# A change to a kernel

A Trainium2 kernel in raw Bass. Each change is traced through the code before it is run; then its result is given, and at the end why.

## The inputs

From the reference program:

~~~python
kernel_name = 'mk_adj_resnorm_d2_adj_r2_7364a3'
~~~

The reference program's inputs, by name, type and shape:

~~~text
x: float32 [16, 512, 512]
adj: float32 [16, 512, 512]
L0_gnn_Wq: float32 [512, 512]
L0_gnn_Wk: float32 [512, 512]
L0_gnn_Wv: float32 [512, 512]
L0_gnn_Wo: float32 [512, 512]
L1_gnn_router_w: float32 [512, 4]
L1_gnn_router_b: float32 [4]
L1_gnn_expert_w: float32 [4, 512, 512]
L1_gnn_bn_gamma: float32 [4, 512]
L1_gnn_bn_beta: float32 [4, 512]
~~~

## The kernel

This version passes the check below. Parts that the changes do not touch are left out, as marked.

~~~python
from contextlib import ExitStack
import concourse.bass as bass
from concourse import mybir
P = 128
F32 = mybir.dt.float32
F32R = mybir.dt.float32r
I32 = mybir.dt.int32
ALU = mybir.AluOpType
ACT = mybir.ActivationFunctionType
AX = mybir.AxisListType
EPS = 1e-5
HEADS = 16
HG = 4
LEAD = 12
EXP_LEAD = 10
TOTAL_UNITS = 2
DVE_TURNED = 3
TASKS = [
    ("V", 0), ("V", 1), ("V", 2), ("V", 3),
    ("K", 2), ("O-", 0), ("O-", 1), ("Q", 3), ("O-", 2), ("K", 3),
    ("O-", 3),
    ("Q+", 0), ("K+", 0), ("sum-", 0), ("S-", 0), ("route-", 0), ("S-", 1),
# ... lines 23 to 25 left out
COST = {"sum-": 0.7, "route-": 0.1}
HALF_SLOTS = [4, 4] * 2 + [3, 3] * 4 + [4, 0] + [3, 3] + [2, 1.5] + [3.3, 3.3] * 7
AHEAD = [("Q+", 0), ("K+", 0), ("Q+", 1), ("K+", 1), ("Q+", 2)]
SPLIT_SLOTS = {1: 0, 3: 1, 5: 2, 7: 3, 9: 4}
def build_gnn_layers(nc, x, xT, adj, adjT, wqT, wkT, wvT, woT, router_w, router_b, experts, gammaT, betaT, out):
    B, N, D = x.shape
    NT = N // P
    DT = D // P
    E = experts.shape[0]
    HD = D // HEADS
    GROUPS = HEADS // HG
    UNITS = GROUPS * NT
    STEPS = UNITS * HG
    PAIRS = UNITS // 2
    BN_OPS = 2 * DT
    HALF_SCALE = 0.5 * float(D) ** -0.5
    assert (N, D, E, HD, HG * HD) == (512, 512, 4, 32, P)
    def by_tile(w):
        return w.rearrange("(t p) n -> p t n", p=P)
    ctx = ExitStack()
    with ctx:
        def sb(name, shape, dt=F32):
            return ctx.enter_context(nc.sbuf_tensor(name, shape, dt))
        def pb(name):
            return ctx.enter_context(nc.psum_tensor(name, [P, 512], F32))
        def sem(name):
            return ctx.enter_context(nc.semaphore(name))
        qk_dram = nc.dram_tensor("qk_split", (2, GROUPS, P, 2, DT, P), F32, kind="Internal").ap()
        vo_dram = nc.dram_tensor("vo_split", (2, P, 2, DT, D), F32, kind="Internal").ap()
        ex_dram = nc.dram_tensor("expert_split", (E, P, 2, DT, D), F32, kind="Internal").ap()
        x1_dram = nc.dram_tensor("x1_kept", (B, NT, P, D), F32, kind="Internal").ap()
        mixed_dram = nc.dram_tensor("mixed_kept", (B, DT, P, N), F32, kind="Internal").ap()
        def overlaid(views, name, shape, dt=F32R):
            with ExitStack() as over:
                plain = [over.enter_context(nc.sbuf_tensor(f"{name}_{n}", [P, 4, 512], F32)) for n in range(views)]
            return [w[:, :, :] for w in plain], sb(name, shape, dt)
        qk_w_f, qk_w = overlaid(1, "qk_w", [P, 2, 2, DT, P])
        slot_a_f, slot_a = overlaid(2, "slot_a", [P, 2, DT, D])
# ... lines 64 to 83 left out
        small = sb("small", [P, 64])
        ones_r = sb("ones_r", [P, 1], F32R)
        eps_c = small[:, 1:2]
        rb, iota4 = small[:, 4:8], small[:, 8:12]
        ln_std, ln_rstd = small[:, 24:28], small[:, 28:32]
        score = small[0:E, 20:21]
        ln_var, ln_half = small[:, 12:16], small[:, 16:20]
        rt = small[:, 40:56].rearrange("p (a e) -> p a e", a=4)
        ln_mv = small[:, 56:64].rearrange("p (t s) -> p t s", s=2)
        nmax = sb("nmax", [P, 4, HG])
        rsum = sb("rsum", [P, 4, HG])
        total = sb("total", [P, 4, HG])
        live = small[:, 32:40].rearrange("p (a j) -> p a j", a=2)
        weight = sb("weight", [P, 2, HG, HD])
        spread = sb("spread", [P, 2 * P])
        ln_raw = sb("ln_raw", [P, NT, 6])
        chosen = sb("chosen", [P, B, E])
        pick = sb("pick", [P, 1], I32)
        s_bank = [pb("s_bank0"), pb("s_bank1")]
        t_bank = [pb("t_bank0"), pb("t_bank1")]
        p_bank = [pb("p_bank0"), pb("p_bank1")]
        o_bank = [pb("o_bank0"), pb("o_bank1")]
        pe = {k: sem("pe_" + k) for k in ("score", "turn", "pv", "Q", "K", "V", "O", "sum", "route", "S", "M")}
        act_pt = sem("act_pt"); act_exp = sem("act_exp"); act_ot = sem("act_ot")
        act_hi = {k: sem("act_hi_" + k) for k in "QKXS"}
        act_v = sem("act_v"); act_mixed = sem("act_mixed"); act_spread = sem("act_spread")
        act_xt = sem("act_xt"); act_at = sem("act_at")
        dve_logit = sem("dve_logit"); dve_total_done = sem("dve_total"); dve_pt = sem("dve_pt")
        dve_stat = sem("dve_stat"); dve_weight = sem("dve_weight"); dve_scaled = sem("dve_scaled")
        dve_lo = {k: sem("dve_lo_" + k) for k in "QKXS"}
        dve_ot = sem("dve_ot"); dve_y = sem("dve_y"); dve_ln = sem("dve_ln"); dve_pick = sem("dve_pick")
        dve_choice = sem("dve_choice"); dve_newton = sem("dve_newton"); dve_chain = sem("dve_chain")
        dve_x1 = sem("dve_x1"); dve_mean = sem("dve_mean"); dve_route = sem("dve_route")
        dve_bn = sem("dve_bn"); dve_xt = sem("dve_xt"); dve_split = sem("dve_split")
        pool_fold1 = sem("pool_fold1"); pool_halved = sem("pool_halved"); pool_fold2 = sem("pool_fold2"); pool_at = sem("pool_at")
        pool_const = sem("pool_const")
        ld_const = sem("ld_const"); ld_raw = sem("ld_raw"); st_split = sem("st_split")
        ld_qw = sem("ld_qw"); ld_kw = sem("ld_kw"); ld_wv = sem("ld_wv"); ld_wo = sem("ld_wo"); ld_ex = sem("ld_ex")
        ld_xt = sem("ld_xt"); ld_at = sem("ld_at"); ld_rw = sem("ld_rw"); ld_x = sem("ld_x")
        ld_adj = [sem(f"ld_adj{t}") for t in range(NT)]
        q_stacked = [sem(f"q_stacked{i}") for i in range(2)]
        k_stacked = [sem(f"k_stacked{i}") for i in range(2)]
        st_x1 = sem("st_x1"); st_mixed = sem("st_mixed")
        dve_count = sem("dve_count"); dve_bnorm = sem("dve_bnorm"); act_bnorm = sem("act_bnorm")
        f_load = [sem(f"f_load{i}") for i in range(B - 1)]
        f_store = sem("f_store")
        act_relu = sem("act_relu"); pool_affine = sem("pool_affine"); pe_back = sem("pe_back")
        dve_res = sem("dve_res"); dve_fmean = sem("dve_fmean"); act_square = sem("act_square")
        act_fstd = sem("act_fstd"); dve_frstd = sem("dve_frstd"); dve_out = sem("dve_out"); pool_out = sem("pool_out")
        passed_sp = sem("passed_sp"); passed_dve = sem("passed_dve")
        def wait(eng, s, b, per, more):
            if isinstance(b, int):
                if per * b + more > 0:
                    eng.wait_ge(s, per * b + more)
            else:
                assert per * 2 + more > 0
                eng.wait_ge(s, b * per + more)
                if eng.engine == mybir.EngineType.SP:
                    settle(eng)
        def settle(eng):
            eng.sem_inc(passed_sp if eng.engine == mybir.EngineType.SP else passed_dve, 1)
        def dram(ap, b, off):
            if isinstance(b, int):
                return ap[b + off]
            rest = " ".join(f"d{i}" for i in range(2, len(ap.shape)))
            return ap[bass.ds(b + off, 1)].rearrange(f"a d1 {rest} -> (a d1) {rest}")
        def present(name, has_prev, has_next, attends):
            if name.endswith("-"):
                return has_prev
            if name.endswith("+"):
                return has_next
            return attends
        EMPTIED = {0: -1, 5: 0, 7: 1, 8: 2, 9: 3, 11: 4, 13: 5, 15: 6}
        bank_of = {}
        for k, t in enumerate(TASKS):
            bank_of[t] = k % 2
        assert len(TASKS) % 2 == 0
        def done_by(b, task):
            name, i = task
            k = name[0] if name[0] in "QKVOSM" else name
            return {
                "Q": (dve_lo["Q"], GROUPS, (i if name == "Q" else GROUPS + i) + 1),
                "K": (dve_lo["K"], GROUPS, (i if name == "K" else GROUPS + i) + 1),
                "V": (act_v, NT, i + 1),
                "O": (dve_y, NT, i + 1 - NT),
                "sum-": (dve_mean, 1, 0),
                "route-": (dve_route, 4, 1 - 4),
                "S": (dve_lo["S"], NT, i + 1 - NT),
                "M": (act_mixed, DT, i + 1 - DT),
            }[k]
        order = TASKS
        def bank_user_before(task, kind, kind_before):
            at = order.index(task)
            for t in reversed(order[:at]):
                if bank_of[t] == bank_of[task] and present(t[0], *kind):
                    return t, 0
            if kind_before is not None:
                for t in reversed(order):
                    if bank_of[t] == bank_of[task] and present(t[0], *kind_before):
                        return t, 1
            return [t for t in AHEAD if bank_of[t] == bank_of[task]][-1], 1
        def wo_home(b):
            return slot_a if b < B else q_stack
        def adj_home(b):
            return slot_b if b < B else xt
        def x1_home(b):
            return x1 if b < B else adj_t
        def x1_lo_home(b):
            return x1_lo if b < B else v_lo
        def wait_bank(eng, b, task, kind, kind_before):
            t, back = bank_user_before(task, kind, kind_before)
            s, per, more = done_by(b, t)
            wait(eng, s, b, per, more - per * back)
        chunks = [(t, c) for t in TASKS for c in range(4)]
        step_chunks, done, allowed = [], 0.0, 0.0
        for step in range(STEPS):
            allowed += HALF_SLOTS[step // 2] / 2
            step_chunks.append([])
            while chunks and (done + 1e-6 < allowed or step == STEPS - 1):
                step_chunks[-1].append(chunks[0])
                done += COST.get(chunks.pop(0)[0][0], 1)
        def plan(u, kind):
            return [[c for c in step_chunks[HG * u + j] if present(c[0][0], *kind)] for j in range(HG)]
        def three_pass(eng, bank, lhs, rhs, kt, last):
            eng.matmul(bank, lhs(0), rhs(0), start=(kt == 0), stop=False)
            eng.matmul(bank, lhs(0), rhs(1), start=False, stop=False)
            return eng.matmul(bank, lhs(1), rhs(0), start=False, stop=last)
        def pe_chunk(eng, b, task, c, kind, kind_before):
            name, i = task
            bank = p_bank[bank_of[task]]
            if c == 0:
                wait_bank(eng, b, task, kind, kind_before)
            if name[0] in "QK":
                which = "QK".index(name[0])
                g = i if not name.endswith("+") else GROUPS + i
                if c == 0:
                    first = sum(t[0] == ("Q+", "K+")[which] for t in AHEAD)
                    wait(eng, (ld_qw, ld_kw)[which], b, GROUPS * 16, (g + 1 - first) * 16)
                    if i == 0:
                        wait(eng, dve_xt, b, DT, 2 * DT)
                        wait(eng, act_xt, b, DT, 2 * DT)
                mm = three_pass(eng, bank[:, :], lambda h: qk_w[:, which, h, c, :], lambda h: xt[:, h, c, :],
                                c, c == DT - 1)
            elif name == "V":
                if c == 0 and i == 0:
                    wait(eng, ld_wv, b, 16, 0)
                    if b == 0:
                        eng.wait_ge(dve_split, 6)
                mm = three_pass(eng, bank[:, :], lambda h: xt[:, h, c, i * P:(i + 1) * P],
                                lambda h: slot_b[:, h, c, :], c, c == DT - 1)
            elif name == "O-":
                if c == 0 and i == 0:
                    wait(eng, ld_wo, b, 16, 0)
                    wait(eng, dve_ot, b, PAIRS, 0)
                mm = three_pass(eng, bank[:, :], lambda h: ot[:, h, c, i * P:(i + 1) * P],
                                lambda h: wo_home(b)[:, h, c, :], c, c == DT - 1)
            elif name == "sum-":
                wait(eng, dve_lo["X"], b, NT, c + 1 - NT)
                for part in (x1t, x1_lo_home(b)):
                    mm = eng.matmul(bank[:, :], ones_r[:, :].to_broadcast([P, P]), part[:, c, :],
                                    start=(c == 0 and part is x1t), stop=(c == NT - 1 and part is not x1t))
            elif name == "route-":
                if c == 0:
                    wait(eng, dve_mean, b, 1, 0)
                    mm = eng.matmul(bank[:, 0:E], score.to_broadcast([E, P]), ident[0:E, 0:E], start=True, stop=True)
                    mm.then_inc(pe["route"], 1)
            elif name == "S-":
                if c == 0 and i == 0:
                    wait(eng, pool_at, b, NT, 0)
                mm = three_pass(eng, bank[:, :], lambda h: (x1t, x1_lo_home(b))[h][:, c, i * P:(i + 1) * P],
                                lambda h: adj_home(b)[:, h, c, :], c, c == NT - 1)
            else:
                if c == 0 and i == 0:
                    wait(eng, dve_lo["S"], b, DT, 0)
                    wait(eng, ld_ex, b, 16, 0)
                mm = three_pass(eng, bank[:, :], lambda h: slot_a[:, h, c, i * P:(i + 1) * P],
                                lambda h: sup[:, h, c, :], c, c == DT - 1)
            if c == 3 and name != "route-":
                mm.then_inc(pe[name.rstrip("+-")], 1)
        def wait_stacked(eng, which, b, g):
            wait(eng, (q_stacked, k_stacked)[which][g % 2], b, GROUPS // 2 * 256, (g // 2 + 1) * 256)
        def pe_scores(eng, b, r):
            u, j = divmod(r, HG)
            g, t = divmod(u, NT)
            if j == 0 and t == 0:
                wait_stacked(eng, 0, b, g)
                wait_stacked(eng, 1, b, g)
            wait(eng, dve_logit, b, STEPS, r - 1)
            eng.matmul(s_bank[r % 2][:, :], q_stack[:, g % 2, j, t * P:(t + 1) * P], k_stack[:, g % 2, j, :],
                       start=True, stop=True).then_inc(pe["score"], 1)
        def wait_turned(eng, b, r):
            u, j = divmod(r, HG)
            if j == DVE_TURNED:
                wait(eng, dve_pt, b, UNITS, u + 1)
            else:
                wait(eng, act_pt, b, (HG - 1) * UNITS, (HG - 1) * u + j + 1 - (j > DVE_TURNED))
        def pe_turn(eng, b, r):
            u, j = divmod(r, HG)
            wait(eng, act_exp, b, STEPS, r + 1)
            wait_turned(eng, b, r - 2)
            for m in range(NT):
                mm = eng.transpose(t_bank[r % 2][:, m * P:(m + 1) * P],
                                   att[:, u % 4, j, m * P:(m + 1) * P], ident[:, :])
            mm.then_inc(pe["turn"], 1)
        def pe_pv(eng, b, pair):
            g, bank = (pair % PAIRS) // 2, o_bank[pair % 2]
            wait(eng, dve_scaled, b, PAIRS, pair - 1)
            wait(eng, dve_weight, b, PAIRS, pair + 1)
            for half in range(2):
                eng.transpose(bank[:, (2 + half) * P:(3 + half) * P],
                              weight[:, half, :, :].rearrange("p j d -> p (j d)"), ident[:, :])
            wait(eng, act_pt, b, (HG - 1) * UNITS, (HG - 1) * 2 * (pair + 1))
            wait(eng, dve_pt, b, UNITS, 2 * (pair + 1))
            if pair >= 0:
                wait(eng, act_v, b, NT, NT)
            for m in range(NT):
                for j in range(HG):
                    head = g * HG + j
                    mm = eng.matmul(bank[j * HD:(j + 1) * HD, 0:2 * P],
                                    v[:, m, head * HD:(head + 1) * HD], pt[:, j, m, :],
                                    start=(m == 0), stop=(m == NT - 1), tile_position=(0, j * HD))
            mm.then_inc(pe["pv"], 1)
        def pe_slot(eng, b, u, kind, kind_before):
            has_prev, has_next, attends = kind
            work = plan(u, kind) if u >= 0 else [[]] * HG
            for j in range(HG):
                r = HG * u + j
                closes = j == 0 and u >= 0 and u % 2 == 0 and (attends if u else has_prev)
                turns = attends and r >= 0
                if turns:
                    pe_turn(eng, b, r)
                if (attends and r + LEAD < STEPS) or (has_next and r + LEAD >= STEPS):
                    pe_scores(eng, b, r + LEAD)
                for task, c in work[j]:
                    pe_chunk(eng, b, task, c, kind, kind_before)
                if closes:
                    pe_pv(eng, b, u // 2 - 1)
        def act_task(eng, b, task, kind):
            name, i = task
            bank = p_bank[bank_of[task]]
            if name[0] in "QK":
                which = "QK".index(name[0])
                g = i if not name.endswith("+") else GROUPS + i
                wait(eng, pe[name[0]], b, GROUPS, g + 1)
                wait_stacked(eng, which, b, g - 1)
                eng.activation(qk_t[:, which, 0, :], bank[:, :], ACT.Copy,
                               scale=HALF_SCALE if which == 0 else 1.0).then_inc(act_hi[name[0]], 1)
            elif name == "V":
                wait(eng, pe["V"], b, NT, i + 1)
                if i == 0:
                    wait(eng, pe["pv"], b, PAIRS, 0)
                eng.activation(v[:, i, :], bank[:, :], ACT.Copy).then_inc(act_v, 1)
            elif name == "S-":
                wait(eng, pe["S"], b, NT, i + 1 - NT)
                if i == 0:
                    wait(eng, pe["M"], b, DT, -DT)
                    if isinstance(b, int) and b == 1:
                        eng.wait_ge(st_split, 16 * SPLIT_STORES)
                eng.activation(sup[:, 0, i, :], bank[:, :], ACT.Copy).then_inc(act_hi["S"], 1)
            elif name == "M-":
                wait(eng, pe["M"], b, DT, i + 1 - DT)
                if i == 0 and b == B:
                    wait(eng, st_mixed, b, 16 * DT, -16 * DT)
                    wait(eng, dve_bn, b, BN_OPS, -BN_OPS)
                eng.activation(x1[:, i, :], bank[:, :], ACT.Copy).then_inc(act_mixed, 1)
        def act_exp_step(eng, b, r):
            u, j = divmod(r, HG)
            wait(eng, dve_logit, b, STEPS, r + 1)
            wait(eng, pool_fold1, b, STEPS, r + 1)
            eng.activation(att[:, u % 4, j, :], att[:, u % 4, j, :], ACT.Exp, bias=nmax[:, u % 4, j:j + 1],
                           scale=-1.0, accum_out=rsum[:, u % 4, j:j + 1]).then_inc(act_exp, 1)
        def act_spread_out(eng, b, pair):
            wait(eng, pe["pv"], b, PAIRS, pair + 1)
            wait(eng, dve_ot, b, PAIRS, pair)
            eng.activation(spread[:, :], o_bank[pair % 2][:, 2 * P:4 * P], ACT.Copy).then_inc(act_spread, 1)
        def act_ot_hi(eng, b, pair):
            g, half = divmod(pair % PAIRS, 2)
            wait(eng, dve_scaled, b, PAIRS, pair + 1)
            if pair == 0:
                wait(eng, pe["O"], b, NT, 2 - NT)
            elif pair == 1:
                wait(eng, pe["O"], b, NT, 0)
            eng.activation(ot[:, 0, g, half * 256:half * 256 + 256], spread[:, :], ACT.Copy).then_inc(act_ot, 1)
        def act_slot(eng, b, u, kind, kind_before):
            has_prev, has_next, attends = kind
            work = plan(u, kind) if u >= 0 else [[]] * HG
            for j in range(HG):
                if u == 7 and has_prev:
                    wait(eng, dve_x1, b, NT, j + 1 - NT)
                    wait(eng, pe["S"], b, DT, -DT)
                    eng.activation(x1t[:, j, :], x1_home(b)[:, j, :], ACT.Copy).then_inc(act_hi["X"], 1)
                if u == 2 and has_prev and attends:
                    if j == 0:
                        wait(eng, pe["V"], b, NT, NT)
                        wait(eng, ld_at, b, 16, 0)
                    eng.activation(slot_b[:, 0, j, :], stage[:, j, :], ACT.Copy).then_inc(act_at, 1)
                if u == 13 and attends and not has_next:
                    if j == 0:
                        wait(eng, pe["V"], b, NT, NT)
                        wait(eng, pe["Q"], b, GROUPS, GROUPS)
                        wait(eng, pe["K"], b, GROUPS, GROUPS)
                        wait(eng, ld_at, b, 16, 16)
                    eng.activation(xt[:, 0, j, :], stage[:, j, :], ACT.Copy).then_inc(act_at, 1)
# ... lines 387 to 393 left out
                e = r + EXP_LEAD
                exps = e >= 0 and ((attends and e < STEPS) or (has_next and e >= STEPS))
                behind_pv = u % 2 == 0 and j == 0
                if exps and behind_pv:
                    act_exp_step(eng, b, e)
                if attends and r >= 0 and j != DVE_TURNED:
                    wait(eng, pe["turn"], b, STEPS, r + 1)
                    if behind_pv:
                        wait(eng, pe["pv"], b, PAIRS, u // 2)
                    eng.activation(pt[:, j, :, (u % 2) * P:(u % 2 + 1) * P],
                                   t_bank[r % 2][:, :].rearrange("p (m n) -> p m n", m=NT),
                                   ACT.Copy).then_inc(act_pt, 1)
                if exps and not behind_pv:
                    act_exp_step(eng, b, e)
                for task, c in work[j]:
# ... lines 409 to 415 left out
        def dve_logits(eng, b, r):
            u, j = divmod(r, HG)
            t = u % NT
            wait(eng, pe["score"], b, STEPS, r + 1)
            if j == 0:
                if u % UNITS < NT:
                    wait(eng, ld_adj[t], b, 16, 16 * (1 + u // UNITS))
                wait(eng, pe["turn"], b, STEPS, 4 * (u - 4) + 4)
            if not isinstance(b, int):
                settle(eng)
            eng.tensor_tensor_reduce(out=att[:, u % 4, j, :], in0=s_bank[r % 2][:, :], in1=adj_t[:, t, :],
                                     scale=-2.0, scalar=3.0e38, op0=ALU.add, op1=ALU.min,
                                     accum_out=nmax[:, u % 4, j:j + 1]).then_inc(dve_logit, 1)
        def dve_turned(eng, b, r):
            u, j = divmod(r, HG)
            wait(eng, pe["turn"], b, STEPS, r + 1)
            wait(eng, pe["pv"], b, PAIRS, u // 2)
            eng.tensor_copy(pt[:, j, :, (u % 2) * P:(u % 2 + 1) * P],
                            t_bank[r % 2][:, :].rearrange("p (m n) -> p m n", m=NT)).then_inc(dve_pt, 1)
        def dve_total(eng, b, u):
            wait(eng, pool_fold2, b, STEPS, HG * (u + 1))
            eng.tensor_reduce(total[:, u % 4, :], fold2[:, u % 2, :, :], AX.X, ALU.add).then_inc(dve_total_done, 1)
        def dve_weights(eng, b, pair):
            at = slice(2 * pair % 4, 2 * pair % 4 + 2)
            wait(eng, dve_total_done, b, UNITS, 2 * pair + 2)
            wait(eng, dve_logit, b, STEPS, 2 * HG * (pair + 1))
            wait(eng, act_exp, b, STEPS, 2 * HG * (pair + 1))
            eng.scalar_tensor_tensor(out=live[:, :, :], in0=total[:, at, :], scalar=0.0, in1=nmax[:, at, :],
                                     op0=ALU.not_equal, op1=ALU.logical_or).then_inc(dve_stat, 1)
            eng.reciprocal(rsum[:, at, :], rsum[:, at, :]).then_inc(dve_stat, 1)
            wait(eng, dve_stat, b, 2 * PAIRS, 2 * (pair + 1))
            wait(eng, pe["pv"], b, PAIRS, pair)
            eng.tensor_tensor(weight[:, :, :, :],
                              rsum[:, at, :].rearrange("p a (j o) -> p a j o", o=1).to_broadcast([P, 2, HG, HD]),
                              live[:, :, :].rearrange("p a (j o) -> p a j o", o=1).to_broadcast([P, 2, HG, HD]),
                              ALU.mult).then_inc(dve_weight, 1)
        def dve_scale(eng, b, pair):
            wait(eng, act_spread, b, PAIRS, pair + 1)
            eng.tensor_tensor(spread[:, :], o_bank[pair % 2][:, 0:256], spread[:, :], ALU.mult).then_inc(dve_scaled, 1)
        def dve_rstd(eng, b):
            n = 13
            count = [0]
            def link(ins):
                count[0] += 1
                ins.then_inc(dve_newton, 1)
                wait(eng, dve_newton, b, n, count[0] - n)
            wait(eng, dve_ln, b, 8, 0)
            link(eng.tensor_scalar(ln_var, ln_mv[:, :, 1], EPS, None, ALU.add))
            link(eng.tensor_scalar(ln_half.bitcast(I32), ln_var.bitcast(I32), 1, None, ALU.logical_shift_right))
            link(eng.tensor_copy(ln_std, ln_half.bitcast(I32)))
            link(eng.tensor_scalar(ln_rstd.bitcast(I32), ln_std, -1.0, float(0x5f3759df), ALU.mult, ALU.add))
            for _ in range(3):
                link(eng.scalar_tensor_tensor(out=ln_half, in0=ln_var, scalar=-0.5, in1=ln_rstd, op0=ALU.mult,
                                              op1=ALU.mult))
                link(eng.tensor_tensor(ln_half, ln_half, ln_rstd, ALU.mult))
                link(eng.scalar_tensor_tensor(out=ln_rstd, in0=ln_half, scalar=1.5, in1=ln_rstd, op0=ALU.add,
                                              op1=ALU.mult))
            assert count[0] == n
        def dve_low(eng, dst, src, hi, scale=1.0):
            if scale == 1.0:
                return eng.tensor_tensor(dst, src, hi.bitcast(F32), ALU.subtract)
            return eng.scalar_tensor_tensor(out=dst, in0=src, scalar=scale, in1=hi.bitcast(F32), op0=ALU.mult,
                                            op1=ALU.subtract)
        def dve_task(eng, b, task, kind):
            name, i = task
            bank = p_bank[bank_of[task]]
            if name[0] in "QK":
                which = "QK".index(name[0])
                g = i if not name.endswith("+") else GROUPS + i
                wait(eng, act_hi[name[0]], b, GROUPS, g + 1)
                dve_low(eng, qk_t[:, which, 1, :], bank[:, :], qk_t[:, which, 0, :],
                        HALF_SCALE if which == 0 else 1.0).then_inc(dve_lo[name[0]], 1)
            elif name == "O-":
                wait(eng, pe["O"], b, NT, i + 1 - NT)
                wait(eng, ld_x, b, 16, 0)
                eng.tensor_tensor(x1_home(b)[:, i, :], bank[:, :], x1_home(b)[:, i, :], ALU.add).then_inc(dve_y, 1)
                wait(eng, dve_y, b, NT, i + 1 - NT)
                eng.bn_stats(ln_raw[:, i, :], x1_home(b)[:, i, :]).then_inc(dve_ln, 1)
                wait(eng, dve_ln, b, 8, 2 * i + 1 - 8)
                settle(eng)
                eng.bn_aggr(ln_mv[:, i, :], ln_raw[:, i, :]).then_inc(dve_ln, 1)
            elif name == "sum-":
                wait(eng, pe["sum"], b, 1, 0)
                wait(eng, ld_rw, b, 16, 0)
                eng.tensor_tensor_reduce(out=bank[0:E, :], in0=bank[0:E, :], in1=stage[0:E, 0, :], scale=1.0 / N, scalar=0.0,
                                         op0=ALU.mult, op1=ALU.add, accum_out=score).then_inc(dve_mean, 1)
            elif name == "route-":
                wait(eng, pe["route"], b, 1, 0)
                eng.tensor_tensor(rt[:, 0, :], bank[:, 0:E], rb[:, :], ALU.add).then_inc(dve_route, 1)
                wait(eng, dve_route, b, 4, -3)
                eng.tensor_reduce(rt[:, 1, 0:1], rt[:, 0, :], AX.X, ALU.max).then_inc(dve_route, 1)
                wait(eng, dve_route, b, 4, -2)
                eng.tensor_scalar(rt[:, 2, :], rt[:, 0, :], rt[:, 1, 0:1], -float(E), ALU.is_ge,
                                  ALU.mult).then_inc(dve_route, 1)
                wait(eng, dve_route, b, 4, -1)
                eng.tensor_tensor(rt[:, 3, :], rt[:, 2, :], iota4[:, :], ALU.add).then_inc(dve_route, 1)
            elif name == "S-":
                wait(eng, act_hi["S"], b, DT, i + 1 - DT)
                dve_low(eng, sup[:, 1, i, :], bank[:, :], sup[:, 0, i, :]).then_inc(dve_lo["S"], 1)
            elif name == "M-":
                wait(eng, act_mixed, b, DT, i + 1 - DT)
                eng.bn_stats(ln_raw[:, i, :], x1[:, i, :]).then_inc(dve_bn, 1)
                wait(eng, dve_bn, b, BN_OPS, 2 * i + 1 - BN_OPS)
                eng.bn_aggr(bn_mv[:, b - 1, i, :], ln_raw[:, i, :]).then_inc(dve_bn, 1)
        def dve_choose(eng, b):
            wait(eng, dve_route, b, 4, 0)
            eng.tensor_reduce(rt[:, 1, 1:2], rt[:, 3, :], AX.X, ALU.min).then_inc(dve_pick, 1)
            wait(eng, dve_pick, b, 3, -2)
            eng.tensor_scalar(pick[:, :], rt[:, 1, 1:2], float(E), float(E - 1), ALU.add,
                              ALU.min).then_inc(dve_pick, 1)
            eng.tensor_scalar(rt[:, 2, :], iota4[:, :], float(E), None, ALU.subtract).then_inc(dve_pick, 1)
            wait(eng, dve_pick, b, 3, 0)
            row = slice(b - 1, b) if isinstance(b, int) else bass.ds(b - 1, 1)
            eng.tensor_scalar(chosen[:, row, :], rt[:, 2:3, :], rt[:, 1, 1:2], None,
                              ALU.is_equal).then_inc(dve_choice, 1)
        def dve_counts(eng):
            eng.wait_ge(dve_choice, B)
            eng.wait_ge(pool_fold2, B * STEPS)
            eng.tensor_reduce(bn_share, chosen.rearrange("p b e -> p e b"), AX.X, ALU.add).then_inc(dve_count, 1)
            eng.wait_ge(dve_count, 1)
            eng.tensor_scalar(bn_share, bn_share, float(N), 1.0, ALU.mult, ALU.max).then_inc(dve_count, 1)
            eng.wait_ge(dve_count, 2)
            eng.reciprocal(bn_share, bn_share).then_inc(dve_count, 1)
            eng.wait_ge(dve_count, 3)
            eng.tensor_scalar(bn_share, bn_share, float(N), None, ALU.mult).then_inc(dve_count, 1)
        def dve_slot(eng, b, u, kind, kind_before):
            has_prev, has_next, attends = kind
            work = plan(u, kind) if u >= 0 else [[]] * HG
            for j in range(HG):
# ... lines 545 to 572 left out
                if u == 8 and j in (1, 2) and has_prev:
# ... lines 574 to 579 left out
                    for t in (2 * j - 2, 2 * j - 1):
                        dve_low(eng, x1_lo_home(b)[:, t, :], x1_home(b)[:, t, :], x1t[:, t, :]).then_inc(dve_lo["X"], 1)
                for task, c in work[j]:
                    if c == 3:
# ... lines 584 to 588 left out
        def pool_slot(eng, b, u, kind, kind_before):
            has_prev, has_next, attends = kind
            for j in range(HG):
                r = HG * u + j + LEAD
                if (attends and r < STEPS) or (has_next and r >= STEPS):
                    uu, jj = divmod(r, HG)
                    wait(eng, dve_logit, b, STEPS, r + 1)
                    wait(eng, pool_fold2, b, STEPS, r)
                    a = att[:, uu % 4, jj, :]
                    eng.tensor_tensor(fold1[:, :], a[:, 0:256], a[:, 256:512], ALU.add).then_inc(pool_fold1, 1)
                    wait(eng, pool_fold1, b, STEPS, r + 1)
                    eng.tensor_tensor(fold1[:, 0:P], fold1[:, 0:P], fold1[:, P:2 * P],
                                      ALU.add).then_inc(pool_halved, 1)
                    wait(eng, pool_halved, b, STEPS, r + 1)
                    if jj == 0:
                        wait(eng, dve_total_done, b, UNITS, uu - 1)
                    eng.tensor_tensor(fold2[:, uu % 2, jj, :], fold1[:, 0:P // 2], fold1[:, P // 2:P],
                                      ALU.add).then_inc(pool_fold2, 1)
# ... lines 607 to 615 left out
        def stack(eng, b, which, g):
            src_sem_hi, src_sem_lo = act_hi["QK"[which]], dve_lo["QK"[which]]
            wait(eng, src_sem_hi, b, GROUPS, g + 1)
            wait(eng, src_sem_lo, b, GROUPS, g + 1)
            wait(eng, pe["score"], b, STEPS, NT * HG * (g - 1))
            dst = (q_stack, k_stack)[which][:, g % 2]
            done = (q_stacked, k_stacked)[which][g % 2]
            for block in range(4):
                part = block // 2 if which == 0 else block % 2
                for j in range(HG):
                    eng.dma_start(dst[block * HD:(block + 1) * HD, j, :].bitcast(F32),
                                  qk_t[j * HD:(j + 1) * HD, which, part, :].bitcast(F32)).then_inc(done, 16)
        def load_qk_w(eng, b, which, g):
            wait(eng, pe["QK"[which]], b, GROUPS, g)
            eng.dma_start(qk_w[:, which].bitcast(F32), qk_dram[which, g % GROUPS]).then_inc((ld_qw, ld_kw)[which], 16)
        def sp_slot(eng, b, u, kind, kind_before):
# ... lines 632 to 689 left out
            if 10 <= u <= 13 and has_next:
                t = u - 10
                wait(eng, dve_logit, b, STEPS, HG * (3 * NT + t + 1))
                eng.dma_start(adj_t[:, t, :], dram(adj, b, 1)[t * P:(t + 1) * P, :]).then_inc(ld_adj[t], 16)
            if u == 12 and has_next:
# ... lines 695 to 707 left out
            for i in {13: (0,), 14: (1,), 15: (2, 3)}.get(u, ()) if has_prev and attends else ():
                wait(eng, act_mixed, b, DT, i + 1 - DT)
                eng.dma_start(dram(mixed_dram, b, -1)[i], x1[:, i, :]).then_inc(st_mixed, 16)
            if u == 15 and has_next:
# ... lines 712 to 718 left out
        def fetch_mixed(eng, i):
            eng.dma_start(y_home[i], mixed_dram[i].rearrange("t p n -> p t n")).then_inc(f_load[i], 16)
        def fetch_x1(eng, i):
            eng.dma_start(z_home[i], x1_dram[i].rearrange("t p n -> p t n")).then_inc(f_load[i], 16)
        def fetch(eng, i):
            fetch_mixed(eng, i)
            fetch_x1(eng, i)
        def sp_last(eng, b, u):
# ... lines 727 to 738 left out
            if u == 13:
                wait(eng, pe["score"], b, STEPS, STEPS)
                eng.dma_start(q_stack[:].bitcast(F32), vo_dram[1]).then_inc(ld_wo, 16)
                wait(eng, dve_logit, b, STEPS, STEPS)
                eng.dma_start(adj_t[:, :, :], x[b].rearrange("(t p) n -> p t n", p=P)).then_inc(ld_x, 16)
                fetch(eng, 1)
                wait(eng, pool_fold2, b, STEPS, STEPS)
                eng.dma_start(gam, gammaT.rearrange("(t p) e -> p t e", p=P)).then_inc(ld_const, 16)
                eng.dma_start(bet, betaT.rearrange("(t p) e -> p t e", p=P)).then_inc(ld_const, 16)
# ... lines 748 to 750 left out
        def sp_tail(eng, b, u):
            if u == 0:
                wait(eng, pe["turn"], b, STEPS, 0)
                fetch(eng, 3)
                fetch(eng, 4)
# ... lines 756 to 775 left out
        SPLIT_STORES = 4 + 4 + 1 + 1 + E
        def dve_split_weights(eng, raw, hilo, n):
            eng.tensor_copy(hilo[:, 0].bitcast(F32R), raw).then_inc(dve_split, 1)
            eng.wait_ge(dve_split, 2 * n + 1)
            eng.tensor_tensor(hilo[:, 1].bitcast(F32R), raw, hilo[:, 0], ALU.subtract).then_inc(dve_split, 1)
        FIRST, MID, LAST, TAIL = (False, True, True), (True, True, True), (True, False, True), (True, False, False)
        def graphs(eng, slot, ahead=None, in_first=None):
# ... lines 783 to 808 left out
        OUT_ORDER = [B - 1] + list(range(B - 1))
        POOL_CHANNELS = (3,)
        POOL_ROWS = (3,)
        block = ctx.enter_context(nc.Block())
        @block.sync
        def _(sp):
            sp.dma_start(raw_buf[0], early[0]).then_inc(ld_raw, 16)
            sp.dma_start(stage[:, :, :], xT[0].rearrange("(t p) n -> p t n", p=P)).then_inc(ld_xt, 16)
            sp.wait_ge(ld_raw, 16)
            sp.dma_start(raw_buf[1], early[1]).then_inc(ld_raw, 16)
            sp.dma_start(rb[:, :], router_b[0:1, :].to_broadcast([P, E])).then_inc(ld_const, 16)
            sp.wait_ge(ld_raw, 32)
            sp.dma_start(x1[:, :, :], by_tile(wvT)).then_inc(ld_raw, 16)
            for t in range(NT):
                sp.dma_start(adj_t[:, t, :], adj[0, t * P:(t + 1) * P, :]).then_inc(ld_adj[t], 16)
            stack(sp, 0, 0, 0)
            stack(sp, 0, 1, 0)
            for which in range(2):
                sp.wait_ge(dve_split, 2 * (which + 1))
                for g in range(GROUPS):
                    sp.dma_start(qk_dram[which, g],
                                 hilo_buf[which][:, :, :, g * P:(g + 1) * P].bitcast(F32)).then_inc(st_split, 16)
            sp.wait_ge(dve_split, 6)
            sp.dma_start(vo_dram[0], slot_b[:].bitcast(F32)).then_inc(st_split, 16)
            stack(sp, 0, 0, 1)
            stack(sp, 0, 1, 1)
            sp.wait_ge(st_split, 16 * 9)
            load_qk_w(sp, 0, 1, 2)
            load_qk_w(sp, 0, 0, 3)
            def late_weights(u):
                if u in SPLIT_SLOTS:
                    n = SPLIT_SLOTS[u]
                    if n == 0:
                        sp.dma_start(x1[:, :, :], late[0]).then_inc(ld_raw, 16)
                    sp.wait_ge(dve_split, 6 + 2 * (n + 1))
                    sp.dma_start(vo_dram[1] if n == 0 else ex_dram[n - 1], sup_w).then_inc(st_split, 16)
                    if n + 1 < len(late):
                        sp.dma_start(x1[:, :, :], late[n + 1]).then_inc(ld_raw, 16)
            graphs(sp, sp_slot, in_first=late_weights)
            sp.wait_ge(st_x1, 16 * (B - 1))
            sp.wait_ge(st_mixed, 16 * DT * (B - 1))
            for n, i in enumerate(OUT_ORDER):
                sp.wait_ge(dve_out, (NT - len(POOL_ROWS)) * (n + 1))
                sp.wait_ge(pool_out, len(POOL_ROWS) * (n + 1))
                sp.dma_start(out[i].rearrange("(t p) n -> p t n", p=P), z_home[i]).then_inc(f_store, 16)
                if n == 1:
                    fetch_mixed(sp, 12)
                if n == 3:
                    fetch(sp, 13)
                if n == 5:
                    fetch(sp, 14)
            sp.wait_ge(f_store, 16 * B)
        @block.gpsimd
        def _(pool):
            pool.memset(ident[:, :], 0.0).then_inc(pool_const, 1)
            pool.memset(ones_r[:, :].bitcast(F32), 1.0).then_inc(pool_const, 1)
            pool.memset(eps_c[:, :], EPS).then_inc(pool_const, 1)
            for e in range(E):
                pool.memset(iota4[:, e:e + 1], float(e)).then_inc(pool_const, 1)
            pool.wait_ge(pool_const, 3 + E)
            pool.affine_select(out=ident[:, :], in_=ident[:, :], compare_op=ALU.not_equal, fill=1.0, base=0,
                               pattern=[[-1, P]], channel_multiplier=1).then_inc(pool_const, 1)
            graphs(pool, pool_slot)
            def affine(n):
                i = OUT_ORDER[n]
                if i < B - 1:
                    pool.wait_ge(f_load[i], 32)
                for t in POOL_CHANNELS:
                    pool.tensor_scalar(y_home[i][:, t, :], y_home[i][:, t, :], g_affine[:, i, t, 0:1],
                                       g_affine[:, i, t, 1:2], ALU.mult, ALU.add).then_inc(pool_affine, 1)
            def normed(n):
                z = z_home[OUT_ORDER[n]]
                pool.wait_ge(dve_frstd, n + 1)
                for t in POOL_ROWS:
                    pool.tensor_scalar(z[:, t, :], z[:, t, :], f_mean[:, n % 2, t:t + 1], f_rstd[:, n % 2, t:t + 1],
                                       ALU.add, ALU.mult).then_inc(pool_out, 1)
            pool.wait_ge(dve_bnorm, 2)
            affine(0)
            for n in range(B):
                if n + 1 < B:
                    affine(n + 1)
                normed(n)
        @block.scalar
        def _(act):
            act.wait_ge(pool_const, 4 + E)
            act.wait_ge(ld_xt, 16)
            act.activation(xt[:, 0, :, :], stage[:, :, :], ACT.Copy).then_inc(act_xt, DT)
            for task in AHEAD:
                act_task(act, -1, task, FIRST)
            act.wait_ge(st_split, 16 * 9)
            graphs(act, act_slot)
            act.wait_ge(dve_bnorm, 1)
            act.activation(bn_moment[:, :, 1, :], bn_moment[:, :, 1, :], ACT.Sqrt, bias=eps_c[:, :]).then_inc(act_bnorm, 1)
            def relu(n):
                i = OUT_ORDER[n]
                if i < B - 1:
                    act.wait_ge(f_load[i], 32)
                for t in range(DT):
                    if t not in POOL_CHANNELS:
                        act.activation(y_home[i][:, t, :], y_home[i][:, t, :], ACT.Relu, bias=g_affine[:, i, t, 1:2],
                                       scale=g_affine[:, i, t, 0:1]).then_inc(act_relu, 1)
            def deviation(n):
                i = OUT_ORDER[n]
                act.wait_ge(dve_fmean, n + 1)
                for t in range(NT):
                    act.activation(y_home[i][:, t, :], z_home[i][:, t, :], ACT.Square, bias=f_mean[:, n % 2, t:t + 1],
                                   accum_out=f_var[:, n % 2, t:t + 1]).then_inc(act_square, 1)
                act.wait_ge(act_square, NT * (n + 1))
                act.activation(f_std[:, n % 2, :], f_var[:, n % 2, :], ACT.Sqrt, bias=eps_c[:, :],
                               scale=1.0 / D).then_inc(act_fstd, 1)
            act.wait_ge(dve_bnorm, 2)
            relu(0)
            for n in range(B):
                if n + 1 < B:
                    relu(n + 1)
                deviation(n)
        @block.vector
        def _(dve):
            dve.wait_ge(ld_raw, 16)
            dve_split_weights(dve, raw_buf[0], sup_w, 0)
            dve.wait_ge(act_xt, DT)
            dve_low(dve, xt[:, 1, :, :], stage[:, :, :], xt[:, 0, :, :]).then_inc(dve_xt, DT)
            dve.wait_ge(ld_raw, 32)
            dve_split_weights(dve, raw_buf[1], ot[:].bitcast(F32), 1)
            for task in AHEAD[:2]:
                dve_task(dve, -1, task, FIRST)
            dve.wait_ge(ld_raw, 48)
            dve_split_weights(dve, x1[:, :, :], slot_b[:].bitcast(F32), 2)
            for task in AHEAD[2:]:
                dve_task(dve, -1, task, FIRST)
# ... lines 939 to 941 left out
            def late_weights(u):
                if u in SPLIT_SLOTS:
                    n = SPLIT_SLOTS[u]
                    dve.wait_ge(ld_raw, 16 * (3 + n + 1))
                    dve.wait_ge(st_split, 16 * (9 + n))
                    dve_split_weights(dve, x1[:, :, :], sup_w, 3 + n)
            graphs(dve, dve_slot, in_first=late_weights)
            chain = [0]
            def link(ins):
                chain[0] += 1
                ins.then_inc(dve_chain, 1)
                dve.wait_ge(dve_chain, chain[0])
# ... lines 954 to 973 left out
            dve.wait_ge(act_bnorm, 1)
            link(dve.reciprocal(spare, spare))
            link(dve.tensor_tensor(bn_affine[:, :, 0, :], spare, gam, ALU.mult))
            link(dve.tensor_tensor(bn_shift, centre, bn_affine[:, :, 0, :], ALU.mult))
# ... lines 978 to 1002 left out
            def normed(n):
                z = z_home[OUT_ORDER[n]]
                dve.wait_ge(act_fstd, n + 1)
                dve.reciprocal(f_rstd[:, n % 2, :], f_std[:, n % 2, :]).then_inc(dve_frstd, 1)
                dve.wait_ge(dve_frstd, n + 1)
                for t in range(NT):
                    if t not in POOL_ROWS:
                        dve.tensor_scalar(z[:, t, :], z[:, t, :], f_mean[:, n % 2, t:t + 1],
                                          f_rstd[:, n % 2, t:t + 1], ALU.add, ALU.mult).then_inc(dve_out, 1)
# ... lines 1012 to 1017 left out
        def _(eng):
            eng.wait_ge(pool_const, 4 + E)
            eng.wait_ge(ld_const, 16)
            for n, task in enumerate(AHEAD):
                earlier = [t for t in AHEAD[:n] if bank_of[t] == bank_of[task]]
                if earlier:
                    s, per, more = done_by(-1, earlier[-1])
                    wait(eng, s, -1, per, more)
                which = "QK".index(task[0][0])
                eng.wait_ge(dve_split, 2 * (which + 1))
                eng.wait_ge(act_xt, DT)
                eng.wait_ge(dve_xt, DT)
                for c in range(DT):
                    mm = three_pass(eng, p_bank[bank_of[task]][:, :],
                                    lambda h: hilo_buf[which][:, h, c, task[1] * P:(task[1] + 1) * P],
                                    lambda h: xt[:, h, c, :], c, c == DT - 1)
                mm.then_inc(pe[task[0][0]], 1)
            graphs(eng, pe_slot)
            for n, i in enumerate(OUT_ORDER):
                eng.wait_ge(act_relu, (DT - len(POOL_CHANNELS)) * (n + 1))
                eng.wait_ge(pool_affine, len(POOL_CHANNELS) * (n + 1))
                for t in range(NT):
                    if NT * n + t >= 8:
                        eng.wait_ge(dve_res, NT * n + t - 7)
                    for c in range(DT):
                        mm = eng.transpose(back_bank[(NT * n + t) % 8][:, c * P:(c + 1) * P],
                                           y_home[i][:, c, t * P:(t + 1) * P], ident[:, :])
                    mm.then_inc(pe_back, 1)
_OUT = (16, 512, 512)
def kernel(**inputs):
# ... lines 1048 to 1050 left out
    def flip(a):
        return np.ascontiguousarray(np.swapaxes(np.asarray(a), -1, -2))
# ... lines 1053 to 1064 left out
    for name, a in laid:
        arrays[f"in_{name}"] = a
        args.append(nc.dram_tensor(f"in_{name}", a.shape, mybir.dt.from_np(a.dtype), kind="ExternalInput").ap())
    args.append(nc.dram_tensor("out_0", _OUT, F32, kind="ExternalOutput").ap())
# ... lines 1069 to 1072 left out
~~~

## The check

Each version is built for the chip and then run in the instruction-level simulator with its race detector on. The run must end, and the outputs must be finite and agree with the reference within bounds. A version can fail by a data race, a semaphore race, a deadlock, NaN or inf, wrong values, a read of memory that it has not written, or a refusal by the build. The simulator fills memory that was never written with NaN and refuses most reads of bytes that still belong to an earlier tile.

## Change 1, to the kernel above

~~~diff
--- before.py
+++ after.py
@@ -106,7 +106,7 @@
         pe = {k: sem("pe_" + k) for k in ("score", "turn", "pv", "Q", "K", "V", "O", "sum", "route", "S", "M")}
         act_pt = sem("act_pt"); act_exp = sem("act_exp"); act_ot = sem("act_ot")
         act_hi = {k: sem("act_hi_" + k) for k in "QKXS"}
-        act_v = sem("act_v"); act_mixed = sem("act_mixed"); act_spread = sem("act_spread")
+        act_v = sem("act_v"); act_mixed = sem("act_mixed"); act_spread = sem("act_spread"); act_std = sem("act_std")
         act_xt = sem("act_xt"); act_at = sem("act_at")
         dve_logit = sem("dve_logit"); dve_total_done = sem("dve_total"); dve_pt = sem("dve_pt")
         dve_stat = sem("dve_stat"); dve_weight = sem("dve_weight"); dve_scaled = sem("dve_scaled")
@@ -182,6 +182,10 @@
                     if bank_of[t] == bank_of[task] and present(t[0], *kind_before):
                         return t, 1
             return [t for t in AHEAD if bank_of[t] == bank_of[task]][-1], 1
+        def bank_at(b, task):
+            if b == B and task[0] in ("O-", "S-"):
+                return (s_bank + t_bank)[task[1]]
+            return p_bank[bank_of[task]]
         def wo_home(b):
             return slot_a if b < B else q_stack
         def adj_home(b):
@@ -210,8 +214,14 @@
             return eng.matmul(bank, lhs(1), rhs(0), start=False, stop=last)
         def pe_chunk(eng, b, task, c, kind, kind_before):
             name, i = task
-            bank = p_bank[bank_of[task]]
-            if c == 0:
+            bank = bank_at(b, task)
+            if c == 0 and b == B and name == "O-":
+                wait(eng, dve_logit, b, STEPS, 0)
+                wait(eng, act_pt, b, (HG - 1) * UNITS, 0)
+                wait(eng, dve_pt, b, UNITS, 0)
+            elif c == 0 and b == B and name == "S-":
+                wait(eng, dve_y, b, NT, 0)
+            elif c == 0:
                 wait_bank(eng, b, task, kind, kind_before)
             if name[0] in "QK":
                 which = "QK".index(name[0])
@@ -253,8 +263,11 @@
                 mm = three_pass(eng, bank[:, :], lambda h: (x1t, x1_lo_home(b))[h][:, c, i * P:(i + 1) * P],
                                 lambda h: adj_home(b)[:, h, c, :], c, c == NT - 1)
             else:
+                if i == 0 and b == B:
+                    wait(eng, dve_lo["S"], b, DT, c + 1 - DT)
                 if c == 0 and i == 0:
-                    wait(eng, dve_lo["S"], b, DT, 0)
+                    if b < B:
+                        wait(eng, dve_lo["S"], b, DT, 0)
                     wait(eng, ld_ex, b, 16, 0)
                 mm = three_pass(eng, bank[:, :], lambda h: slot_a[:, h, c, i * P:(i + 1) * P],
                                 lambda h: sup[:, h, c, :], c, c == DT - 1)
@@ -320,7 +333,7 @@
                     pe_pv(eng, b, u // 2 - 1)
         def act_task(eng, b, task, kind):
             name, i = task
-            bank = p_bank[bank_of[task]]
+            bank = bank_at(b, task)
             if name[0] in "QK":
                 which = "QK".index(name[0])
                 g = i if not name.endswith("+") else GROUPS + i
@@ -368,6 +381,13 @@
             has_prev, has_next, attends = kind
             work = plan(u, kind) if u >= 0 else [[]] * HG
             for j in range(HG):
+                if (u, j) == (2, 0) and not attends:
+                    wait(eng, dve_newton, b, 13, -13)
+                    eng.activation(ln_std[:, 0:1], eps_c[:, :], ACT.Sqrt, bias=eps_c[:, :]).then_inc(act_std, 1)
+                if (u, j) == (6, 2) and not attends:
+                    eng.wait_ge(act_std, 1)
+                    wait(eng, dve_ln, b, 8, 0)
+                    eng.activation(ln_std, ln_mv[:, :, 1], ACT.Sqrt, bias=eps_c[:, :]).then_inc(act_std, 1)
                 if u == 7 and has_prev:
                     wait(eng, dve_x1, b, NT, j + 1 - NT)
                     wait(eng, pe["S"], b, DT, -DT)
@@ -453,6 +473,11 @@
             wait(eng, act_spread, b, PAIRS, pair + 1)
             eng.tensor_tensor(spread[:, :], o_bank[pair % 2][:, 0:256], spread[:, :], ALU.mult).then_inc(dve_scaled, 1)
         def dve_rstd(eng, b):
+            if b == B:
+                eng.wait_ge(act_std, 2)
+                eng.reciprocal(ln_rstd, ln_std).then_inc(dve_newton, 1)
+                eng.wait_ge(dve_newton, 13 * (B - 1) + 1)
+                return
             n = 13
             count = [0]
             def link(ins):
@@ -478,7 +503,7 @@
                                             op1=ALU.subtract)
         def dve_task(eng, b, task, kind):
             name, i = task
-            bank = p_bank[bank_of[task]]
+            bank = bank_at(b, task)
             if name[0] in "QK":
                 which = "QK".index(name[0])
                 g = i if not name.endswith("+") else GROUPS + i
@@ -884,9 +909,10 @@
                                        ALU.add, ALU.mult).then_inc(pool_out, 1)
             pool.wait_ge(dve_bnorm, 2)
             affine(0)
+            affine(1)
             for n in range(B):
-                if n + 1 < B:
-                    affine(n + 1)
+                if n + 2 < B:
+                    affine(n + 2)
                 normed(n)
         @block.scalar
         def _(act):
@@ -918,9 +944,10 @@
                                scale=1.0 / D).then_inc(act_fstd, 1)
             act.wait_ge(dve_bnorm, 2)
             relu(0)
+            relu(1)
             for n in range(B):
-                if n + 1 < B:
-                    relu(n + 1)
+                if n + 2 < B:
+                    relu(n + 2)
                 deviation(n)
         @block.vector
         def _(dve):
~~~

### Trace

1. Hunks in order:
- New semaphore `act_std`.
- `bank_at`: at `b == B`, "O-" and "S-" task i uses `(s_bank + t_bank)[i]`, so s_bank0, s_bank1, t_bank0, t_bank1.
- `pe_chunk`: at B, O- waits on `dve_logit`, `act_pt` and `dve_pt`, and S- waits on `dve_y`; other tasks keep `wait_bank`.
- `pe_chunk`: M- 0 at B waits on `dve_lo["S"]` chunk by chunk.
- `act_task` and `dve_task` take `bank_at`.
- `act_slot`: two Sqrt activations on `ln_std` when `not attends`.
- `dve_rstd` at B: one reciprocal replaces 13 Newton links.
- Pool `affine` and ACT `relu` run two graphs ahead instead of one.

2. Which b reach the branches? `TAIL = (True, False, False)` is the only kind without attends. The output order and the final counts put it at b = B = 16 (`_OUT` has 16). The calls in `graphs` are left out. A register-valued b would already meet `b < B` and `i == 0 and b == B` in the printed passing code, so the comparison itself is an existing form. Its result for a register lies outside the printed lines.

3. O- banks. Earlier users of s_bank are `pe_scores` (PE write) and `dve_logits` (DVE read). Earlier users of t_bank are `pe_turn`, with readers on ACT (`act_pt`) and DVE (`dve_pt`). The waits at B are `dve_logit` 16*STEPS, with STEPS = 4*4*4 = 64, so 1024; `act_pt` 3*16*16 = 768; `dve_pt` 16*16 = 256. Each graph adds 64, 48 and 16, so every reader of graphs 0 to 15 has finished. PE's own earlier writes to those banks were read by these same instructions. Can the wait block for ever? `pe_pv(eng, B, -1)` in the tail already waits for `act_pt` 768 and `dve_pt` 256, and no tail step makes scores or turns. It closes.

4. O- readers. DVE adds `bank[:, :]` into `x1_home(b)` and raises `dve_y`. The four O- tasks sit in four separate banks, so O-1 written while DVE reads O-0 is no bank conflict. The operands stay fp32 PSUM in, SBUF second input, so one PSUM input per VectorE instruction.

5. S- banks. S- i reuses the bank of O- i. Its wait is `dve_y` NT*16 + 0 = 64, meaning O-3's DVE read is done too. ACT then reads S- i after `pe["S"]`, DVE after `act_hi["S"]`: ordered against each other within a bank. PE writing t_bank0 while ACT reads s_bank1 touches different banks. The next writer of these banks would be the closing transposes, which wait on `act_relu`; ACT reaches it only after `dve_bnorm`, after DVE's graphs. Fine.

6. p_bank in the tail now carries only sum-, route- and M-, yet `wait_bank` still computes on the old owner. Is a real owner missed? sum- (index 13, bank 1): the walk back skips absent Q+, K3 and Q3 and reaches O-0 (index 5), giving `dve_y` 61. The true last user of p_bank1 is an M- of b = 15, read by ACT with `act_mixed`. DVE waited on that `act_mixed` in its own M- task before `bn_stats`, long before it issues the tail's `dve_lo["X"]`, on which sum- waits for every chunk. Ordered. route- (index 15, bank 1) finds sum-, `dve_mean`: the true owner.

7. First M- on each bank. In bank 1 the walk finds either route- itself or an S- after it. DVE waits on `dve_route` after its read of the route bank, before going on to the later S- subtraction, so that S-'s `dve_lo["S"]` covers the read. In bank 0 the S- wait comes after the same sum- chain of step 6. Later M- tasks find an M- and `act_mixed`. The end of TASKS is left out, but both cases hold.

8. M- 0 partial waits: c = 0 gives 4*16 + 1 - 4 = 61, c = 3 gives 64. Chunk c reads `sup[:, h, c, :]`, written by S- c on ACT (hi) and DVE (lo); DVE's lo waited on the hi. M- 1 to 3 follow c = 3 on PE. `ld_ex` is still waited at c = 0 before `slot_a`.

9. Sqrt pair. At (2,0) ACT waits `dve_newton` 13*16 - 13 = 195, the total after b = 15, so DVE's last read of `ln_std` is complete. It writes column 0 from `eps_c`, initialised under `pool_const`, which ACT waited for. At (6,2) it waits `act_std` 1, then `dve_ln` 8*16 = 128 (all four bn_aggr), then writes [P,4] from `ln_mv[:, :, 1]`, also [P,4]. The Trainium skill's ScalarE page gives `func(scale*in + bias)`, so this is sqrt(var + eps), and shipped sqrt error is tens of ULP, harmless here.

10. `dve_rstd` at B: wait `act_std` 2, reciprocal, `dve_newton` becomes 196, waited 13*15 + 1 = 196. `ln_rstd` is [P,4] like `ln_std`, overwritten at the same place in the DVE stream as before and after the same `dve_ln` total. Does anyone still want 208? The printed waits on `dve_newton` are `link` (not reached) and the new ACT one. Left-out lines of `dve_slot` or others could hold another; that cannot be judged.

11. Cycle between ACT and DVE? Half slots allow 16 chunks by u = 2, 40 by u = 6, 44 by the middle of u = 6; O-3 (chunks 40 to 43) ends at u = 6, j = 1. PE needs no late ACT work for it, DVE's O-3 precedes `dve_rstd` as the old `dve_ln` wait already required, and ACT's `dve_x1` wait is at u = 7. No cycle shows.

12. Run-ahead. First trip: relu/affine 0, 1, 2 before deviation/normed 0, all under `dve_bnorm` 2. Middle, n = 11: relu(13) is i = 12, whose `fetch_mixed` SP issues after output n = 1. n = 12 wants i = 13 (after n = 3), n = 13 wants i = 14 (after n = 5). Each trigger precedes its consumer by many trips. At n = 14 and 15 nothing more is issued; totals stay B graphs. Counters `act_relu` and `pool_affine` keep their increment order, and PE still takes them graph by graph. `deviation(n)` overwrites `y_home` of n, not n + 2; any reuse goes through the `f_load` wait, and SP fetches only after outputs that imply deviation of the earlier graph. `y_home` definitions are left out.

13. Weighing. The riskiest new access is tail O- writing t_bank and s_bank, closed by `wait(eng, act_pt, b, (HG - 1) * UNITS, 0)` and its two neighbours. Next is the changed `dve_newton` total, closed as far as printed by `13 * (B - 1) + 1`. No printed line leads to a failure; the expectation is that it passes, with left-out slot lines as the residue of doubt.

Verdict before the run: it passes the check (chance of passing: 83 in 100).

### Result

The version passed the check.

## Why change 1 passed

A near version failed with a data race:

~~~text
RaceCondition: Single-core race (core 0)
WRITE(small) without proper synchronization with prior op READ(small) which is Activation instruction #2546, but this WRITE is only synchronized with Activation instructions through #2545.
Prior Instruction I-17874 : ACT Activation wait:S[dve_newton]>=195 out=[dt.float32@small_set+24:[[64, 128], [1, 4]]] in=[dt.float32@small_set+57:[[64, 128], [2, 4]], dt.float32@small_set+1:[[64, 128], [1, 1]], 1, 0] func=ActivationFunctionType.Sqrt  update:S[act_std]++1
Current Instruction I-25355 : DVE BNStatsAggregate out=[dt.float32@small_set+56:[[64, 128], [1, 2]]] in=[dt.float32@ln_raw_set:[[24, 128], [1, 6]]]  update:S[dve_ln]++1
~~~

From that version to this one:

~~~diff
--- before.py
+++ after.py
@@ -384,6 +384,7 @@
                 if (u, j) == (2, 0) and not attends:
                     wait(eng, dve_newton, b, 13, -13)
-                    eng.activation(ln_std, ln_mv[:, :, 1], ACT.Sqrt, bias=eps_c[:, :]).then_inc(act_std, 1)
+                    eng.activation(ln_std[:, 0:1], eps_c[:, :], ACT.Sqrt, bias=eps_c[:, :]).then_inc(act_std, 1)
                 if (u, j) == (6, 2) and not attends:
+                    eng.wait_ge(act_std, 1)
                     wait(eng, dve_ln, b, 8, 0)
                     eng.activation(ln_std, ln_mv[:, :, 1], ACT.Sqrt, bias=eps_c[:, :]).then_inc(act_std, 1)
~~~

The easiest place to break is the early Sqrt at `(u, j) == (2, 0)`. Nothing holds back the tail's O- tasks until it has run.

In the near version it read `ln_mv[:, :, 1]`: the message shows input `small_set+57`, step 2, count 4. Its wait `S[dve_newton]>=195` orders it after the fifteenth Newton chain, the one run at b = 15 (13 × 15 = 195). Nothing makes DVE wait for it before the tail's bn_aggr; `eng.wait_ge(act_std, 2)` comes only later, in `dve_rstd`. The tail's `eng.bn_aggr(ln_mv[:, i, :], ln_raw[:, i, :])` writes `small_set+56`, count 2, so word 57 is shared. The detector named that pair, I-17874 and I-25355, DVE being ordered with ACT only through #2545.

Here the early Sqrt reads `eps_c[:, :]`, whose printed memset is long done, and writes only `ln_std[:, 0:1]`. DVE's next printed use of `ln_std` is the reciprocal behind `eng.wait_ge(act_std, 2)`. The added `eng.wait_ge(act_std, 1)` orders the second Sqrt's write over the first; the near run stopped on the other pair, so what omitting that wait alone would do is not run.

The second Sqrt reads `ln_mv` after `dve_ln` 128, when all four bn_aggr are done. The rule, that a read needs ordering before a later write by another engine, comes from the message and the code. The pass settles nothing about the chip.

The trace in hindsight. The forecast was right. Step 9 decided it: the early Sqrt takes `eps_c`, and the second waits for `dve_ln` 128. It did not set out the hazard with bn_aggr, and step 13 ranked the PSUM banks as riskiest instead.

Step 10 is false in "the printed waits on `dve_newton` are `link` (not reached) and the new ACT one": `eng.wait_ge(dve_newton, 13 * (B - 1) + 1)` is a third, for 196.

The counts 1024, 768, 256, 64, 195 and 128 recount correctly. Steps 2, 7, 10, 11 and 12 rested partly on left-out lines. In the simulator, the pass settles the doubts about an unseen `dve_newton` wait and `y_home` reuse.

To carry over. When an activation is issued early only ahead of its real use, check that its operands are not rewritten by another engine that does not wait for it first. Check also that its output is ordered before the later real write.
